# A change to a kernel

A Trainium2 kernel in raw Bass for eight cores. Each change is traced through the code before it is run; then its result is given, and at the end why.

## The inputs

The reference program's inputs, by name, type and shape, before any split over the cores:

~~~text
L0_attn_x: float32 [4, 4096, 2048]
L0_attn_Wq: float32 [2048, 2048]
L0_attn_bq: float32 [2048]
L0_attn_Wk: float32 [2048, 2048]
L0_attn_bk: float32 [2048]
L0_attn_Wv: float32 [2048, 2048]
L0_attn_bv: float32 [2048]
L0_attn_Wo: float32 [2048, 2048]
L0_attn_bo: float32 [2048]
L0_ffn_ln_w: float32 [2048]
L0_ffn_ln_b: float32 [2048]
L0_ffn_W1: float32 [8192, 2048]
L0_ffn_b1: float32 [8192]
L0_ffn_W2: float32 [2048, 8192]
L0_ffn_b2: float32 [2048]
~~~

## The kernel

This version passes the check below. Parts that the changes do not touch are left out, as marked.

~~~python
import math
import numpy as np
import concourse.bass as bass
import concourse.mybir as mybir
F32 = mybir.dt.float32
BF16 = mybir.dt.bfloat16
I32 = mybir.dt.int32
I16 = mybir.dt.int16
AF = mybir.ActivationFunctionType
ALU = mybir.AluOpType
AX = mybir.AxisListType
B, S, E, H, D = 4, 4096, 2048, 16, 128
F1 = 8192
T = 2048
KT = E // 128
INVSQ = 1.0 / math.sqrt(D)
EPS = 1e-5
QCLAMP = 2.0 ** -40
EXPMASK = 0x7F800000
INVBASE = 254 << 23
EXPMASK16 = 0x7F80
INVBASE16 = 254 << 7
MAGIC = 12582912.0
PRECLIP = 127.4
RSQ_SEED = 0x5F3759DF
SQ_SEED = 0x1FBD1DF5
GUARD = 1.06
UNITS = ([("V", g, 0) for g in range(4)]
         + [(k, g, 0) for g in range(4) for k in ("K", "Q")]
         + [("V", 0, 1)] + [("K", g, 1) for g in range(4)] + [("V", g, 1) for g in range(1, 4)])
PERIODS = [(u, b) for b in range(4) for u in (0, 1)]
for _u in range(2, len(UNITS)):
    PERIODS += [(_u, b) for b in (range(4) if UNITS[_u][2] == 0 else range(4, 8))]
NP_ = len(PERIODS)
NE = 4 * NP_
USLOT = [0, 1, 2] + [k % 2 for k in range(len(UNITS) - 3)]
UUSE = [sum(1 for w in range(u) if USLOT[w] == USLOT[u]) for u in range(len(UNITS))]
ULAST = [max(p for p in range(NP_) if PERIODS[p][0] == u) for u in range(len(UNITS))]
NQ = 128
def period_of(kind, g, b):
    u = UNITS.index((kind, g, 0 if b < 4 else 1))
    return PERIODS.index((u, b))
def pe_order():
    tiles = {}
    for p, (u, b) in enumerate(PERIODS):
        if u == 0:
            tiles[("before", p)] = range(4 * b, 4 * b + 4)
        if u in (2, 3):
            tiles[("after", p)] = [16 + (u - 2) * 4 + b]
        if u == 11:
            tiles[("after", p)] = [24 + 2 * b, 25 + 2 * b]
    due = None
    for p, (u, b) in enumerate(PERIODS):
        for i in tiles.get(("before", p), ()):
            yield ("T", i)
        for s in range(4):
            yield ("E", 4 * p + s)
            if s == 1 and due is not None:
                yield ("N", due)
                due = None
        if UNITS[u][0] != "V":
            due = p
        for i in tiles.get(("after", p), ()):
            yield ("T", i)
ORDER = list(pe_order())
QAFTER = {}
def _spread():
    slack, done = 0.0, 0
    first = 4 * ULAST[2] + 3
    for n, (what, i) in enumerate(ORDER):
        if what == "E":
            slack += 4.2 - (0.0 if UNITS[PERIODS[i // 4][0]][0] == "V" else 2.9)
            if i < first:
                slack = 0.0
        elif what == "T":
            slack -= 3.7
        elif what == "N":
            slack -= 0.8
        while slack >= 9.2 and done < NQ:
            QAFTER[n] = QAFTER.get(n, 0) + 1
            done += 1
            slack -= 9.2
    return done
QA = _spread()
F1_ORDER = [("F1", 0, 0), ("F1", 0, 1), ("F1", 1, 0), ("F2", 0), ("F1", 1, 1), ("F1", 2, 0), ("F2", 1),
            ("F1", 2, 1), ("F1", 3, 0), ("F2", 2), ("F1", 3, 1), ("F2", 3)]
HALVES = [x[1:] for x in F1_ORDER if x[0] == "F1"]
GSLOT = {(0, 0): 0, (0, 1): 1, (1, 0): 2, (1, 1): 0, (2, 0): 1, (2, 1): 2, (3, 0): 0, (3, 1): 1}
def build():
    nc = bass.Bass("TRN2", target_bir_lowering=False)
    sems = {}
    def sem(name):
        if name not in sems:
            sems[name] = nc.alloc_semaphore(name)
        return sems[name]
    def din(name, shape, dtype=F32):
        return nc.dram_tensor(name, shape, dtype, kind="ExternalInput").ap()
# ... lines 98 to 112 left out
    lnb_t = din("lnb_t", [128, E])
    cosT = din("cosT", [128, S])
    ssT = din("ssT", [128, S])
    eye = din("eye", [128, 128])
    outT = nc.dram_tensor("outT", [KT, 128, T], F32, kind="ExternalOutput").ap()
    def dtmp(name, shape, dtype):
        return nc.dram_tensor(name, shape, dtype, kind="Internal").ap()
# ... lines 120 to 125 left out
    w1q = dtmp("w1q", [64, 128, KT * 128], BF16)
    w2q = dtmp("w2q", [KT, 128, 64 * 128], BF16)
    acc_h = dtmp("acc_h", [KT, 128, T], F32)
    nm_h = dtmp("nm_h", [4, 48], F32)
    base = 16512
    top = [base]
    def const(name, shape, dtype):
        size = int(np.prod(shape[1:])) * (2 if dtype in (BF16, I16) else 4)
        t = nc.alloc_sbuf_tensor_at(name, shape, dtype, offset=top[0])
        top[0] += (size + 31) // 32 * 32
        return t
    ident = const("ident", [128, 128], BF16)
    ones = const("ones", [128, 128], BF16)
    bq_s = const("bq_s", [128, H], F32)
    bk_s = const("bk_s", [128, H], F32)
    bv_s = const("bv_s", [128, H], BF16)
    bo_s = const("bo_s", [128, KT], F32)
    b1_s = const("b1_s", [128, 64], F32)
    b2_s = const("b2_s", [128, KT], F32)
    boe = const("boe", [128, KT], F32)
    cneg = const("cneg", [128, H], F32)
    nmax = const("nmax", [128, 48], F32)
    kqm = const("kqm", [128, 2, H], F32)
    bst = const("bst", [128, 2, 4, 6], F32)
    stt = const("stt", [128, 2, 16], F32)
    qam = const("qam", [128, 64], F32)
    qsc = const("qsc", [128, 64], F32)
    qiv = const("qiv", [128, 64], F32)
    pam = const("pam", [128, 128], BF16)
    psc = const("psc", [128, 128], BF16)
    piv = const("piv", [128, 128], BF16)
    R0 = (top[0] + 63) // 64 * 64
    KB = 1024
    def at(name, shape, dtype, kb):
        return nc.alloc_sbuf_tensor_at(name, shape, dtype, offset=R0 + int(kb * KB))
    xnt = at("xnt", [128, 6, KT, 512], BF16, 0)
    wsl = [at("w_a", [128, KT, 512], BF16, 96), at("w_b", [128, KT, 512], BF16, 112),
           at("w_c", [128, KT, 512], BF16, 128)]
    qin = at("qin", [128, 2, 2048], F32, 128)
    qout = at("qout", [128, 32, 128], BF16, 144)
    xb = at("xb", [128, 2, E], F32, 152)
    xnb = at("xnb", [128, 2, E], BF16, 168)
    stage = at("stage", [128, 2, 4, 512], BF16, 176)
    sq = at("sq", [128, 4, 512], BF16, 184)
    t1 = at("t1", [128, 2, 512], F32, 188)
    t2 = at("t2", [128, 2, 512], F32, 192)
    nall = at("nall", [128, 4, 48], F32, 184)
    cosb = at("cosb", [128, T], BF16, 196)
    ssb = at("ssb", [128, T], BF16, 200)
    av = at("av", [128, H, T], BF16, 0)
    wos = [at("wo_a", [128, KT, 512], BF16, 64), at("wo_b", [128, KT, 512], BF16, 188)]
    kts = [at("kt_a", [128, S], BF16, 152), at("kt_b", [128, S], BF16, 80)]
    qts = [at("qt_a", [128, T], BF16, 160), at("qt_b", [128, T], BF16, 88)]
    vhs = [at("vh_a", [128, 32, D], BF16, 164), at("vh_b", [128, 32, D], BF16, 92)]
    pt = at("pt", [128, 6, 1024], BF16, 100)
    rec = at("rec", [128, 2, 512], F32, 112)
    xp = at("xp", [128, 2, E], BF16, 116)
    hb = at("hb", [128, E], BF16, 124)
    hf32 = at("hf32", [128, E], F32, 176)
    xq = at("xq", [128, E], BF16, 184)
    lnw = at("lnw", [128, E], F32, 188)
    lnb = at("lnb", [128, E], F32, 196)
    xtt = at("xtt", [128, 4, 512], F32, 168)
    acs = at("acs", [128, 2, 512], F32, 176)
    gsl = [at(f"g_{i}", [128, 32, 512], BF16, 32 * i) for i in range(3)]
    xlt = [at("xlt_a", [128, KT, 512], BF16, 96), at("xlt_b", [128, KT, 512], BF16, 168)]
    w1t = at("w1t", [128, 6, KT, 128], BF16, 112)
    w2t = at("w2t", [128, 2, 64, 128], BF16, 136)
    g1 = at("g1", [128, 2, 2, 512], BF16, 184)
    xft = at("xft", [128, 2, 512], BF16, 188)
    acl = at("acl", [128, 2, 512], F32, 190)
    h2 = at("h2", [128, 2, 512], BF16, 194)
    fo = at("fo", [128, 512], BF16, 196)
    ob = at("ob", [128, 2, 512], F32, 198)
    psum = nc.alloc_psum_tensor("psum", [128, 8, 512], F32)
    def bk(i):
        return psum[:, i, :]
    def tp_half(n):
        return psum[:, 5 + n % 2, :].bitcast(BF16)
    def v_evict_count(e):
        a = sum(1 for x in range(e + 1) if UNITS[PERIODS[x // 4][0]][0] == "V")
        return a, e + 1 - a
    EV = [v_evict_count(e) for e in range(NE)]
    def is_v(e):
        return UNITS[PERIODS[e // 4][0]][0] == "V"
    def wait_evicted(eng, e):
        if is_v(e):
            eng.wait_ge(sem("s_vev"), EV[e][0])
        else:
            eng.wait_ge(sem("v_rope"), EV[e][1])
    def wait_stored(eng, p):
        eng.wait_ge(sem(f"st_done{p % 2}"), 16 * (p // 2 + 1))
    NORMS = [i for what, i in ORDER if what == "N"]
    NCOL = {}
    for p in range(NP_):
        kind, g, _ = UNITS[PERIODS[p][0]]
        if kind == "K":
            NCOL[p] = g * 8 + PERIODS[p][1]
        elif kind == "Q":
            NCOL[p] = 32 + g * 4 + PERIODS[p][1]
    def bcast_mid(a2d, n, m):
        return bass.AP(a2d.tensor, a2d.offset, [a2d.ap[0], [0, n], [1, m]])
    def bcast_in(a2d, n, m):
        return bass.AP(a2d.tensor, a2d.offset, [a2d.ap[0], [1, n], [0, m]])
    NQK = sum(1 for e in range(NE) if not is_v(e))
    with nc.Block() as blk:
        @blk.gpsimd
        def _(g):
            g.memset(ones[:], 1.0).then_inc(sem("g_ones"), 1)
            g.dma_start(ident[:], eye).then_inc(sem("c_id"), 16)
            def load_unit(u):
                kind, grp, _ = UNITS[u]
                src = {"V": wv_u, "K": wk_u, "Q": wq_u}[kind]
                s = USLOT[u]
                for k4 in range(4):
                    g.dma_start(wsl[s][:, 4 * k4:4 * k4 + 4, :],
                                src[grp, :, k4 * 2048:(k4 + 1) * 2048]).then_inc(sem(f"w_ld{s}"), 16)
            load_unit(0)
            for dst, src, name in ((bq_s, bqT, "c_bq"), (bk_s, bkT, "c_bk"), (bv_s, bvT, "c_bv"),
                                   (bo_s, boT, "c_bo"), (b1_s, b1T, "c_b1"), (b2_s, b2T, "c_b2")):
                g.dma_start(dst[:], src).then_inc(sem(name), 16)
            load_unit(1)
            load_unit(2)
            g.dma_start(cosb[:], cosT[:, 0:T]).then_inc(sem("c_cos"), 16)
            g.dma_start(ssb[:], ssT[:, 0:T]).then_inc(sem("c_ss"), 16)
            for u in range(3, len(UNITS)):
                prev = max(w for w in range(u) if USLOT[w] == USLOT[u])
                g.wait_ge(sem("t_e"), 4 * ULAST[prev] + 4)
                load_unit(u)
                if u == 12:
                    g.wait_ge(sem("v_rope"), EV[4 * ULAST[11] + 3][1])
                    g.dma_start(cosb[:], cosT[:, T:S]).then_inc(sem("c_cos"), 16)
                    g.dma_start(ssb[:], ssT[:, T:S]).then_inc(sem("c_ss"), 16)
            g.wait_ge(sem("v_nm"), len(NORMS))
            for j in range(4):
                g.dma_start(nm_h[j:j + 1, :], nmax[32 * j:32 * j + 1, :]).then_inc(sem("nm_st"), 16)
            g.wait_ge(sem("nm_st"), 64)
            nsrc = bass.AP(nm_h.tensor, nm_h.offset, [[0, 128], [1, 192]])
            g.dma_start(nall[:].rearrange("p a b -> p (a b)"), nsrc).then_inc(sem("nm_ld"), 16)
            def load_wo(wu):
                for k4 in range(4):
                    g.dma_start(wos[wu % 2][:, 4 * k4:4 * k4 + 4, :],
                                wo_u[wu, :, k4 * 2048:(k4 + 1) * 2048]).then_inc(sem(f"wo_ld{wu % 2}"), 16)
            g.wait_ge(sem("t_e"), NE)
            load_wo(0)
            g.wait_ge(sem("v_prep"), 16)
            load_wo(1)
            for wu in (2, 3):
                g.wait_ge(sem("t_c"), 16 * (wu - 1))
                load_wo(wu)
            g.wait_ge(sem("v_c"), 64)
            for r in range(64 + 1):
                if r < 64:
                    tb, et = r // 16, r % 16
                    tok = slice(tb * 512, (tb + 1) * 512)
                    if r == 0:
                        for p in range(2):
                            g.wait_ge(sem(f"ac_st{p}"), 16 * 32)
                        g.wait_ge(sem("xnt_st"), 16 * 4)
                    if r >= 2:
                        g.wait_ge(sem("v_out"), r - 1)
                    g.dma_start(xft[:, r % 2, :], xnT_h[et, :, tok]).then_inc(sem(f"xf_ld{r % 2}"), 16)
                    g.dma_start(acl[:, r % 2, :], acc_h[et, :, tok]).then_inc(sem(f"ac_ld{r % 2}"), 16)
                if r >= 1:
                    q = r - 1
                    g.wait_ge(sem("v_out"), q + 1)
                    g.dma_start(outT[q % 16, :, (q // 16) * 512:(q // 16 + 1) * 512],
                                ob[:, q % 2, :]).then_inc(sem(f"o_st{q % 2}"), 16)
            for p in range(2):
                g.wait_ge(sem(f"o_st{p}"), 16 * 32)
        @blk.sync
        def _(sy):
            def load_x(i):
                if i >= 2:
                    sy.wait_ge(sem("s_xn"), i - 1)
                sy.dma_start(xb[:, i % 2, :], xs[i * 128:(i + 1) * 128, :]).then_inc(sem(f"x_ld{i % 2}"), 16)
            def chunk_src(c):
                src = w1h if c < 64 else w2h
                c = c % 64
                return src[c // 2, :, (c % 2) * 2048:(c % 2 + 1) * 2048]
            def load_q(c):
                if c >= NQ:
                    return
                if c < 2:
                    sy.wait_ge(sem("t_e"), 4 * ULAST[2] + 4)
                sy.dma_start(qin[:, c % 2, :], chunk_src(c)).then_inc(sem(f"q_ld{c % 2}"), 16)
            def after_q(c):
                sy.wait_ge(sem("v_q"), c + 1)
                if c % 2 == 1:
                    if c < 64:
                        pair = c // 2
                        for s in range(2):
                            dst = w1q[2 * pair + s].rearrange("(a b) x -> b a x", a=2)
                            src = qout[64 * s:64 * s + 64].rearrange("b (a x) o -> b a (x o)", a=2)
                            sy.dma_start(dst, src).then_inc(sem("q_st"), 16)
                    else:
                        pair = c // 2 - 32
                        et, gg = pair // 2, pair % 2
                        sy.dma_start(w2q[et, :, gg * 4096:(gg + 1) * 4096],
                                     qout[:].rearrange("p a b -> p (a b)")).then_inc(sem("q_st"), 32)
                load_q(c + 2)
            load_x(0)
            load_x(1)
            c = 0
            first_q = False
            for n, (what, i) in enumerate(ORDER):
                if what == "T" and i + 2 < 32:
                    load_x(i + 2)
                if what == "E" and i == 4 * ULAST[2] + 3:
                    load_q(0)
                    load_q(1)
                for _ in range(QAFTER.get(n, 0)):
                    after_q(c)
                    c += 1
            def load_head(h):
                s = h % 2
                if h >= 2:
                    sy.wait_ge(sem("t_s"), 64 * (h - 1))
                grp = h // 4
                need = ([period_of("K", grp, b) for b in range(8)] + [period_of("Q", grp, b) for b in range(4)]
                        + [period_of("V", grp, b) for b in range(8)])
                for par in range(2):
                    wait_stored(sy, max(p for p in need if p % 2 == par))
                sy.dma_start(kts[s][:], k_t[h]).then_inc(sem(f"k_ld{s}"), 16)
                sy.dma_start(qts[s][:], q_t[h]).then_inc(sem(f"qh_ld{s}"), 16)
                if h >= 2:
                    sy.wait_ge(sem("t_p"), 64 * (h - 1))
                sy.dma_start(vhs[s][:].rearrange("p a b -> p (a b)"), v_h[h]).then_inc(sem(f"v_ld{s}"), 16)
            sy.wait_ge(sem("s_tp"), 64)
            sy.wait_ge(sem("xn_st0"), 16 * 8)
            sy.wait_ge(sem("xn_st1"), 16 * 8)
            load_head(0)
            sy.wait_ge(sem("t_e"), NE)
            load_head(1)
            sy.wait_ge(sem("st_done0"), 16 * (NP_ // 2))
            sy.wait_ge(sem("st_done1"), 16 * (NP_ // 2))
            sy.wait_ge(sem("v_st"), NQK)
            sy.dma_start(lnw[:], lnw_t).then_inc(sem("c_lnw"), 16)
            sy.dma_start(lnb[:], lnb_t).then_inc(sem("c_lnb"), 16)
            def load_p(m):
                if m >= 2:
                    sy.wait_ge(sem("v_prep"), m - 1)
                sy.dma_start(xp[:, m % 2, :], xn_h[m * 128:(m + 1) * 128, :]).then_inc(sem(f"p_ld{m % 2}"), 16)
            load_p(0)
            load_p(1)
            for gq in range(64):
                if gq % 4 == 0 and 4 <= gq and gq // 4 + 1 < H:
                    load_head(gq // 4 + 1)
                if gq % 4 == 1 and gq // 4 < 16:
                    m = gq // 4
                    sy.wait_ge(sem("v_prep"), m + 1)
                    sy.dma_start(xlq_h[m * 128:(m + 1) * 128, :], xq[:]).then_inc(sem("xlq_st"), 16)
                    if m + 2 < 16:
                        load_p(m + 2)
                if c < NQ:
                    after_q(c)
                    c += 1
                    if gq % 4 == 3 and c < NQ:
                        after_q(c)
                        c += 1
            def load_xlt(tb):
                if tb == 1:
                    sy.wait_ge(sem("v_c"), 64)
                    sy.wait_ge(sem("ac_st0"), 16 * 32)
                    sy.wait_ge(sem("ac_st1"), 16 * 32)
                if tb >= 2:
                    sy.wait_ge(sem("t_f"), 64 * (tb - 1))
                for kt in range(KT):
                    sy.dma_start(xlt[tb % 2][:, kt, :],
                                 xlq_h[tb * 512:(tb + 1) * 512, kt * 128:(kt + 1) * 128],
                                 transpose=True).then_inc(sem(f"xl_ld{tb % 2}"), 16)
            def load_w1(f):
                t_, a = HALVES[f // 32]
                ot = a * 32 + f % 32
                if f >= 6:
                    sy.wait_ge(sem("t_f"), f - 5)
                sy.dma_start(w1t[:, f % 6].rearrange("p a b -> p (a b)"),
                             w1q[ot]).then_inc(sem(f"w1_ld{f % 6}"), 16)
            def load_w2(r):
                if r >= 2:
                    sy.wait_ge(sem("t_r"), r - 1)
                sy.dma_start(w2t[:, r % 2].rearrange("p a b -> p (a b)"),
                             w2q[r % 16]).then_inc(sem(f"w2_ld{r % 2}"), 16)
            def load_xt(n):
                wu, tb, e4 = n // 16, (n // 4) % 4, n % 4
                if n >= 4:
                    sy.wait_ge(sem("v_c"), n - 3)
                sy.dma_start(xtt[:, n % 4, :],
                             xT[wu * 4 + e4, :, tb * 512:(tb + 1) * 512]).then_inc(sem(f"xt_ld{n % 4}"), 16)
# ... lines 415 to 427 left out
            for step in F1_ORDER:
                if step[0] == "F1":
                    if step[2] == 1 and step[1] >= 1 and step[1] + 1 < 4:
                        pass
                    for _ in range(32):
# ... lines 433 to 442 left out
        def _(t):
            t.wait_ge(sem("c_id"), 16)
            t.wait_ge(sem("g_ones"), 1)
            ntp = 0
            for what, i in ORDER:
                if what == "T":
                    t.wait_ge(sem("s_xn"), i + 1)
                    for hf in range(2):
# ... lines 451 to 457 left out
                        ntp += 1
                elif what == "N":
                    k = NORMS.index(i)
                    t.wait_ge(sem("s_sq"), 4 * (k + 1))
# ... lines 462 to 466 left out
                else:
# ... lines 468 to 476 left out
                    for kt in range(KT):
# ... lines 478 to 480 left out
                        else:
                            mm = t.matmul(bk(e % 5), w[:, kt, s4 * 128:(s4 + 1) * 128], xnt[:, b % 6, kt, :],
                                          start=(kt == 0), stop=(kt == KT - 1))
                    mm.then_inc(sem("t_e"), 1)
            for e in range(NE - 5, NE):
                wait_evicted(t, e)
            for gp in range(1024 + 2):
# ... lines 488 to 499 left out
                if gp >= 2:
                    gv = gp - 2
                    gq, h, i = gv // 16, gv // 64, gv % 16
                    if gv % 64 == 0:
                        t.wait_ge(sem(f"v_ld{h % 2}"), 16 * (h // 2 + 1))
                    if i == 0 and gq >= 2:
                        t.wait_ge(sem("v_av"), gq - 1)
                    t.wait_ge(sem("s_p"), gv + 1)
# ... lines 508 to 517 left out
            for wu in range(4):
# ... lines 519 to 529 left out
                for tb in range(4):
                    for e4 in range(4):
                        n = wu * 16 + tb * 4 + e4
                        if n < 4:
                            t.wait_ge(sem("s_p"), 1024)
                        elif n < 6:
                            t.wait_ge(sem("v_av"), 64)
                        if wu == 0:
# ... lines 538 to 545 left out
            RING = [6, 7, 4, 5, 0, 1, 2, 3]
            ev = []
            f = r = 0
            def wait_bank(n):
                if n < 2:
                    t.wait_ge(sem("v_boe"), 3 + n)
                elif n < 8:
                    t.wait_ge(sem("v_c"), 59 + n - 2)
                else:
                    kind, k = ev[n - 8]
                    t.wait_ge(sem("s_e1" if kind == "F1" else "s_e2"), k + 1)
            for step in F1_ORDER:
                if step[0] == "F1":
                    tb = step[1]
                    t.wait_ge(sem(f"xl_ld{tb % 2}"), 256 * (tb // 2 + 1))
                    for _ in range(32):
# ... lines 562 to 567 left out
                        mm.then_inc(sem("t_f"), 1)
                        ev.append(("F1", f))
                        f += 1
                else:
# ... lines 572 to 574 left out
                    for et in range(16):
# ... lines 576 to 582 left out
                        mm.then_inc(sem("t_r"), 1)
                        ev.append(("F2", r))
                        r += 1
        @blk.scalar
        def _(sc):
            def normalize(i):
                sc.wait_ge(sem("v_ln"), i + 1)
                if i >= 2:
                    sc.wait_ge(sem("t_tp"), 2 * (i - 1))
                    if i - 2 < 16:
                        sc.wait_ge(sem(f"xn_st{i % 2}"), 16 * ((i - 2) // 2 + 1))
                sc.activation(xnb[:, i % 2, :], xb[:, i % 2, :], AF.Identity,
                              bias=stt[:, i % 2, 7:8], scale=stt[:, i % 2, 4:5]).then_inc(sem("s_xn"), 1)
                if i < 16:
                    sc.wait_ge(sem("s_xn"), i + 1)
                    sc.dma_start(xn_h[i * 128:(i + 1) * 128, :], xnb[:, i % 2, :]).then_inc(sem(f"xn_st{i % 2}"), 16)
            def square(e, k):
                sc.wait_ge(sem("v_st"), k + 1)
                if k % 4 == 0 and k >= 4:
                    sc.wait_ge(sem("t_n"), k // 4)
                p = e // 4
                sc.activation(sq[:, k % 4, :], stage[:, p % 2, e % 4, :], AF.Square).then_inc(sem("s_sq"), 1)
                if e % 4 == 3:
                    kind, grp, _ = UNITS[PERIODS[p][0]]
                    b = PERIODS[p][1]
                    dst = (k_t if kind == "K" else q_t)[4 * grp:4 * grp + 4, :, b * 512:(b + 1) * 512]
                    sc.dma_start(dst.rearrange("h d t -> d h t"),
                                 stage[:, p % 2]).then_inc(sem(f"st_done{p % 2}"), 16)
            normalize(0)
            normalize(1)
            ntp = nv = nk = 0
            late = []
            for what, i in ORDER:
                if what == "T":
                    b = i // 4
                    for hf in range(2):
                        sc.wait_ge(sem("t_tp"), ntp + 1)
                        if b >= 6 and i % 4 == 0 and hf == 0:
                            last = max(p for p in range(NP_) if PERIODS[p][1] == b - 6)
                            sc.wait_ge(sem("t_e"), 4 * last + 4)
                            if b - 6 < 4:
                                sc.wait_ge(sem("xnt_st"), 16 * (b - 5))
# ... lines 625 to 627 left out
                        ntp += 1
                    if i % 4 == 3 and b < 4:
                        sc.wait_ge(sem("s_tp"), ntp)
                        if b >= 1:
# ... lines 632 to 634 left out
                    if i + 2 < 32:
                        normalize(i + 2)
                elif what == "E":
                    e = i
                    if late:
                        square(late.pop(), nk)
                        nk += 1
                    if is_v(e):
                        p = e // 4
                        sc.wait_ge(sem("t_e"), e + 1)
                        if e % 4 == 0 and p >= 2:
                            wait_stored(sc, p - 2)
                        sc.activation(stage[:, p % 2, :, (e % 4) * 128:(e % 4 + 1) * 128],
                                      bk(e % 5).rearrange("p (a d) -> p a d", d=128),
                                      AF.Copy).then_inc(sem("s_vev"), 1)
                        nv += 1
                        if e % 4 == 3:
# ... lines 652 to 654 left out
                            sc.dma_start(v_h[4 * grp:4 * grp + 4, :, b * 512:(b + 1) * 512].rearrange("h p x -> p h x"),
                                         stage[:, p % 2]).then_inc(sem(f"st_done{p % 2}"), 16)
                    else:
                        late.append(e)
            assert not late
            sc.wait_ge(sem("v_cn"), 1)
            for gp in range(1024):
# ... lines 662 to 664 left out
                    sc.wait_ge(sem("t_p"), gp - 5)
                sc.activation(pt[:, gp % 6, :], psum[:, 2 * (gp % 2):2 * (gp % 2) + 2, :].rearrange("p a b -> p (a b)"),
                              AF.Exp, bias=cneg[:, h:h + 1], scale=INVSQ).then_inc(sem("s_p"), 1)
            for n in range(64):
                wu, tb, e4 = n // 16, (n // 4) % 4, n % 4
                sc.wait_ge(sem("v_c"), n + 1)
                sc.dma_start(acc_h[wu * 4 + e4, :, tb * 512:(tb + 1) * 512],
                             acs[:, n % 2, :]).then_inc(sem(f"ac_st{n % 2}"), 16)
            RING = [6, 7, 4, 5, 0, 1, 2, 3]
            sc.wait_ge(sem("c_b1"), 16)
            sc.wait_ge(sem("c_b2"), 16)
            n = f = r = 0
            for step in F1_ORDER:
                if step[0] == "F1":
                    half = step[1:]
                    hidx = HALVES.index(half)
                    gs = gsl[GSLOT[half]]
                    before = [x for x in HALVES[:hidx] if GSLOT[x] == GSLOT[half]]
                    for j in range(32):
                        pr = (f // 2) % 2
                        sc.wait_ge(sem("t_f"), f + 1)
                        ot = half[1] * 32 + j
                        sc.activation(g1[:, pr, f % 2, :], bk(RING[n % 8]), AF.Identity,
                                      bias=b1_s[:, ot:ot + 1]).then_inc(sem("s_e1"), 1)
                        f += 1
                        n += 1
                        if j % 2 == 1:
                            if j == 1 and before:
                                sc.wait_ge(sem("t_r"), 16 * (before[-1][0] + 1))
                            sc.wait_ge(sem("s_e1"), f)
                            sc.activation(gs[:, j - 1:j + 1, :].rearrange("p a t -> p (a t)"),
                                          g1[:, pr].rearrange("p a t -> p (a t)"),
                                          AF.Gelu_apprx_tanh).then_inc(sem("s_g"), 1)
                else:
                    for et in range(16):
                        sc.wait_ge(sem("t_r"), r + 1)
                        if r >= 2:
                            sc.wait_ge(sem("v_out"), r - 1)
                        sc.activation(h2[:, r % 2, :], bk(RING[n % 8]), AF.Identity,
                                      bias=b2_s[:, et:et + 1]).then_inc(sem("s_e2"), 1)
                        r += 1
                        n += 1
        @blk.vector
        def _(v):
            own = [0]
            def mark(ins):
                ins.then_inc(sem("v_own"), 1)
                own[0] += 1
            def mine():
                v.wait_ge(sem("v_own"), own[0])
            def rstd(st_, var):
                mark(v.tensor_scalar(st_[:, 2:3], var, EPS, None, ALU.add))
                mark(v.tensor_scalar(st_[:, 3:4], var, EPS, -0.5, ALU.add, ALU.mult))
                mine()
                mark(v.tensor_single_scalar(st_[:, 5:6].bitcast(I32), st_[:, 2:3].bitcast(I32), 1,
                                            ALU.logical_shift_right))
                mine()
                mark(v.tensor_scalar(st_[:, 4:5].bitcast(I32), st_[:, 5:6].bitcast(I32), -1, RSQ_SEED,
                                     ALU.mult, ALU.add))
                for _ in range(3):
                    mine()
                    mark(v.scalar_tensor_tensor(st_[:, 6:7], st_[:, 4:5], st_[:, 3:4], st_[:, 4:5],
                                                ALU.mult, ALU.mult))
                    mine()
                    mark(v.scalar_tensor_tensor(st_[:, 4:5], st_[:, 6:7], 1.5, st_[:, 4:5], ALU.add, ALU.mult))
                mine()
            def stats(x, k):
                for j in range(4):
                    ins = v.bn_stats(bst[:, k, j, :], x[:, j * 512:(j + 1) * 512])
                mark(ins)
                mine()
                mark(v.bn_aggr(stt[:, k, 0:2], bst[:, k].rearrange("p a b -> p (a b)")))
                mine()
                rstd(stt[:, k], stt[:, k, 1:2])
            def layernorm(i):
                k = i % 2
                v.wait_ge(sem(f"x_ld{k}"), 16 * (i // 2 + 1))
                stats(xb[:, k, :], k)
                v.scalar_tensor_tensor(stt[:, k, 7:8], stt[:, k, 0:1], -1.0, stt[:, k, 4:5],
                                       ALU.mult, ALU.mult).then_inc(sem("v_ln"), 1)
            def quant(c):
                k = c % 2
                x = qin[:, k, :]
                x3 = x.rearrange("p (j o) -> p j o", o=64)
                v.wait_ge(sem(f"q_ld{k}"), 16 * (c // 2 + 1))
                mark(v.tensor_reduce(qam[:], x.rearrange("p (j o) -> p o j", o=64), AX.X, ALU.max,
                                     apply_absolute_value=True))
                mine()
                mark(v.tensor_single_scalar(qsc[:].bitcast(I32), qam[:].bitcast(I32), EXPMASK, ALU.bitwise_and))
                mine()
                mark(v.tensor_scalar(qsc[:], qsc[:], QCLAMP, 2.0 ** -6, ALU.max, ALU.mult))
                mine()
                mark(v.tensor_scalar(qiv[:].bitcast(I32), qsc[:].bitcast(I32), -1, INVBASE, ALU.mult, ALU.add))
                mine()
                mark(v.tensor_tensor(x3, x3, bcast_mid(qiv[:], 32, 64), ALU.mult))
                mine()
                mark(v.tensor_scalar(x, x, PRECLIP, MAGIC, ALU.min, ALU.add))
                mine()
                if k == 0 and c >= 2:
                    v.wait_ge(sem("q_st"), 32 * (c // 2))
                v.scalar_tensor_tensor(qout[:, :, k * 64:(k + 1) * 64], x3, MAGIC, bcast_mid(qsc[:], 32, 64),
                                       ALU.subtract, ALU.mult).then_inc(sem("v_q"), 1)
            def rope_products(e, nr):
                p = e // 4
                kind, grp, _ = UNITS[PERIODS[p][0]]
                h = 4 * grp + e % 4
                b = PERIODS[p][1] % 4
                cols = slice(b * 512, (b + 1) * 512)
                bias = bk_s if kind == "K" else bq_s
                ps = bk(e % 5)
                v.wait_ge(sem("t_e"), e + 1)
                if nr % 2 == 0 and nr == 0:
                    for name in ("c_bq", "c_bk"):
                        v.wait_ge(sem(name), 16)
                half = 1 if PERIODS[p][1] >= 4 else 0
                v.wait_ge(sem("c_cos"), 16 * (half + 1))
                v.wait_ge(sem("c_ss"), 16 * (half + 1))
                k = nr % 2
                if nr >= 2:
                    v.wait_ge(sem("v_st"), nr - 1)
                v.scalar_tensor_tensor(t1[:, k, :], ps, bias[:, h:h + 1], cosb[:, cols], ALU.add, ALU.mult)
                v.scalar_tensor_tensor(t2[0:64, k, :], psum[64:128, e % 5, :], bias[64:128, h:h + 1],
                                       ssb[64:128, cols], ALU.add, ALU.mult)
                v.scalar_tensor_tensor(t2[64:128, k, :], psum[0:64, e % 5, :], bias[0:64, h:h + 1],
                                       ssb[0:64, cols], ALU.add, ALU.mult).then_inc(sem("v_rope"), 1)
            def rope_sum(e, nr):
                p = e // 4
                v.wait_ge(sem("v_rope"), nr + 1)
                if e % 4 == 0 and p >= 2:
                    wait_stored(v, p - 2)
                v.tensor_tensor(stage[:, p % 2, e % 4, :], t1[:, nr % 2, :], t2[:, nr % 2, :],
                                ALU.add).then_inc(sem("v_st"), 1)
            layernorm(0)
            layernorm(1)
            nr = c = 0
            held = None
            for n, (what, i) in enumerate(ORDER):
                if what == "T":
                    if i + 2 < 32:
                        layernorm(i + 2)
                elif what == "E" and not is_v(i):
                    rope_products(i, nr)
                    if held is not None:
                        rope_sum(held, nr - 1)
                    held = i
                    nr += 1
                elif what == "E" and held is not None:
                    rope_sum(held, nr - 1)
                    held = None
                elif what == "N":
                    k = NORMS.index(i)
                    v.wait_ge(sem("t_n"), k + 1)
                    col = NCOL[i]
                    v.tensor_reduce(nmax[:, col:col + 1], bk(7), AX.X, ALU.max).then_inc(sem("v_nm"), 1)
                for _ in range(QAFTER.get(n, 0)):
                    quant(c)
                    c += 1
            v.wait_ge(sem("nm_ld"), 16)
            for a in range(4):
                mark(v.tensor_reduce(kqm[:, 0].rearrange("p (g a) -> p a g", a=4)[:, a, :],
                                     nall[:, a, 0:32].rearrange("p (g b) -> p g b", b=8), AX.X, ALU.max))
                mark(v.tensor_reduce(kqm[:, 1].rearrange("p (g a) -> p a g", a=4)[:, a, :],
                                     nall[:, a, 32:48].rearrange("p (g b) -> p g b", b=4), AX.X, ALU.max))
            mine()
            mark(v.tensor_tensor(kqm[:, 0], kqm[:, 0], kqm[:, 1], ALU.mult))
            mine()
            mark(v.tensor_single_scalar(kqm[:, 1].bitcast(I32), kqm[:, 0].bitcast(I32), 1, ALU.logical_shift_right))
            mine()
            mark(v.tensor_scalar(kqm[:, 0].bitcast(I32), kqm[:, 1].bitcast(I32), 1, SQ_SEED, ALU.mult, ALU.add))
            mine()
            v.tensor_scalar(cneg[:], kqm[:, 0], -INVSQ * GUARD, None, ALU.mult).then_inc(sem("v_cn"), 1)
            def prep(m):
                k = m % 2
                x = xp[:, k, :]
                v.wait_ge(sem(f"p_ld{k}"), 16 * (m // 2 + 1))
                if m == 0:
                    v.wait_ge(sem("c_lnw"), 16)
                    v.wait_ge(sem("c_lnb"), 16)
                stats(x, k)
                mark(v.scalar_tensor_tensor(stt[:, k, 7:8], stt[:, k, 0:1], -1.0, stt[:, k, 4:5],
                                            ALU.mult, ALU.mult))
                mine()
                mark(v.tensor_scalar(hf32[:], x, stt[:, k, 4:5], stt[:, k, 7:8], ALU.mult, ALU.add))
                mine()
                mark(v.tensor_tensor(hf32[:], hf32[:], lnw[:], ALU.mult))
                mine()
                mark(v.tensor_tensor(hb[:], hf32[:], lnb[:], ALU.add))
                mine()
                hb3 = hb[:].rearrange("p (b j) -> p b j", j=32)
                mark(v.tensor_reduce(pam[:, 0:64], hb3, AX.X, ALU.max, apply_absolute_value=True))
                mine()
                mark(v.tensor_single_scalar(psc[:, 0:64].bitcast(I16), pam[:, 0:64].bitcast(I16), EXPMASK16,
                                            ALU.bitwise_and))
                mine()
                mark(v.tensor_scalar(psc[:, 0:64], psc[:, 0:64], QCLAMP, 2.0 ** -6, ALU.max, ALU.mult))
                mine()
                mark(v.tensor_scalar(piv[:, 0:64].bitcast(I16), psc[:, 0:64].bitcast(I16), -1, INVBASE16,
                                     ALU.mult, ALU.add))
                mine()
                mark(v.tensor_tensor(hb3, hb3, bcast_in(piv[:, 0:64], 64, 32), ALU.mult))
                mine()
                mark(v.tensor_scalar(hb[:], hb[:], MAGIC, MAGIC, ALU.add, ALU.subtract))
                mine()
                mark(v.tensor_scalar(hb[:], hb[:], 127.0, None, ALU.min))
                mine()
                if m >= 1:
                    v.wait_ge(sem("xlq_st"), 16 * m)
                dst = xq[:].rearrange("p (kt a b) -> p b a kt", a=2, b=64)
                src = hb[:].rearrange("p (b a kt) -> p b a kt", a=2, kt=16)
                sc4 = bass.AP(psc[:].tensor, psc[:].offset, [psc[:].ap[0], [1, 64], [0, 2], [0, 16]])
                v.tensor_tensor(dst, src, sc4, ALU.mult).then_inc(sem("v_prep"), 1)
            for gq in range(64):
                h, qb = gq // 4, gq % 4
                v.wait_ge(sem("t_p"), 16 * (gq + 1))
                mark(v.reciprocal(rec[:, gq % 2, :], bk(6 + gq % 2)))
                mine()
                v.tensor_tensor(av[:, h, qb * 512:(qb + 1) * 512], bk(4 + gq % 2), rec[:, gq % 2, :],
                                ALU.mult).then_inc(sem("v_av"), 1)
                if gq % 4 == 1:
                    prep(gq // 4)
                if c < NQ:
                    quant(c)
                    c += 1
                    if gq % 4 == 3 and c < NQ:
                        quant(c)
                        c += 1
            assert c == NQ
            v.wait_ge(sem("c_bo"), 16)
            for n in range(64):
                wu, tb, e4 = n // 16, (n // 4) % 4, n % 4
                et = wu * 4 + e4
                if n % 16 == 0:
                    v.wait_ge(sem("t_bv"), wu + 1)
                    v.tensor_tensor(boe[:, wu * 4:wu * 4 + 4], psum[:, 6 + wu % 2, 0:4], bo_s[:, wu * 4:wu * 4 + 4],
                                    ALU.add).then_inc(sem("v_boe"), 1)
                    v.wait_ge(sem("v_boe"), wu + 1)
                v.wait_ge(sem("t_c"), n + 1)
                v.wait_ge(sem(f"xt_ld{n % 4}"), 16 * (n // 4 + 1))
                if n >= 2:
                    v.wait_ge(sem(f"ac_st{n % 2}"), 16 * (n // 2))
                v.scalar_tensor_tensor(acs[:, n % 2, :], bk(n % 6), boe[:, et:et + 1], xtt[:, n % 4, :],
                                       ALU.add, ALU.add).then_inc(sem("v_c"), 1)
            def gquant(hidx, quarter):
                x = gsl[GSLOT[HALVES[hidx]]][:, :, quarter * 128:(quarter + 1) * 128]
                if quarter == 0:
                    v.wait_ge(sem("s_g"), 16 * (hidx + 1))
                mark(v.tensor_reduce(pam[:], x.rearrange("p j t -> p t j"), AX.X, ALU.max,
                                     apply_absolute_value=True))
                mine()
                mark(v.tensor_single_scalar(psc[:].bitcast(I16), pam[:].bitcast(I16), EXPMASK16, ALU.bitwise_and))
                mine()
                mark(v.tensor_scalar(psc[:], psc[:], QCLAMP, 2.0 ** -6, ALU.max, ALU.mult))
                mine()
                mark(v.tensor_scalar(piv[:].bitcast(I16), psc[:].bitcast(I16), -1, INVBASE16, ALU.mult, ALU.add))
                mine()
                mark(v.tensor_tensor(x, x, bcast_mid(piv[:], 32, 128), ALU.mult))
                mine()
                mark(v.tensor_scalar(x, x, MAGIC, MAGIC, ALU.add, ALU.subtract))
                mine()
                mark(v.tensor_scalar(x, x, 127.0, None, ALU.min))
                mine()
                v.tensor_tensor(x, x, bcast_mid(psc[:], 32, 128), ALU.mult).then_inc(sem("v_gq"), 1)
            def epilogue(r):
                v.wait_ge(sem("s_e2"), r + 1)
                v.wait_ge(sem(f"xf_ld{r % 2}"), 16 * (r // 2 + 1))
                if r >= 1:
                    v.wait_ge(sem("v_out"), r)
                mark(v.tensor_tensor(fo[:], xft[:, r % 2, :], h2[:, r % 2, :], ALU.add))
                mine()
                v.wait_ge(sem(f"ac_ld{r % 2}"), 16 * (r // 2 + 1))
                if r >= 2:
                    v.wait_ge(sem(f"o_st{r % 2}"), 16 * (r // 2))
                v.tensor_tensor(ob[:, r % 2, :], fo[:], acl[:, r % 2, :], ALU.add).then_inc(sem("v_out"), 1)
            waiting = []
            hidx = r = 0
            for step in F1_ORDER:
# ... lines 941 to 945 left out
                else:
                    need = max(HALVES.index((step[1], a)) for a in range(2))
                    while waiting and waiting[0][0] <= need:
                        gquant(*waiting.pop(0))
                    for et in range(16):
# ... lines 951 to 955 left out
_ROPE_BASE = 10000.0
def _rope_tables():
    inv_freq = 1.0 / _ROPE_BASE ** (np.arange(0, D, 2, dtype=np.float32) / D)
    pos = np.arange(S, dtype=np.float32)
    freqs = np.outer(pos, inv_freq)
    emb = np.concatenate([freqs, freqs], axis=-1)
    cos = np.cos(emb).astype(np.float32)
    sin = np.sin(emb).astype(np.float32)
    ss = np.concatenate([sin[:, :64], -sin[:, 64:]], axis=1)
    return cos, ss
def _units(w):
    return np.ascontiguousarray(w.T.reshape(KT, 128, 4, 512).transpose(2, 1, 0, 3).reshape(4, 128, KT * 512))
def _cols(b):
    return np.ascontiguousarray(b.reshape(-1, 128).T)
def _stage(inputs, core, shared, cos, ss):
    b, h = core // 2, core % 2
    x = inputs["L0_attn_x"]
    perm = np.concatenate([np.arange(h * T, (h + 1) * T), np.arange((1 - h) * T, (2 - h) * T)])
    d = dict(shared)
    d["xs"] = np.ascontiguousarray(x[b][perm])
    d["xT"] = np.ascontiguousarray(x[b, h * T:(h + 1) * T].T.reshape(KT, 128, T))
    d["cosT"] = np.ascontiguousarray(cos[perm].T)
    d["ssT"] = np.ascontiguousarray(ss[perm].T)
    return d
def kernel(**inputs):
# ... lines 981 to 1013 left out
~~~

## The check

Each version is built for the chip and then run in the instruction-level simulator with its race detector on. The run must end, and the outputs must be finite and agree with the reference within bounds. A version can fail by a data race, a semaphore race, a deadlock, NaN or inf, wrong values, a read of memory that it has not written, or a refusal by the build. The simulator fills memory that was never written with NaN and refuses most reads of bytes that still belong to an earlier tile.

## Change 1, to the kernel above

~~~diff
--- before.py
+++ after.py
@@ -248,14 +248,29 @@
             load_unit(2)
             g.dma_start(cosb[:], cosT[:, 0:T]).then_inc(sem("c_cos"), 16)
             g.dma_start(ssb[:], ssT[:, 0:T]).then_inc(sem("c_ss"), 16)
+            def rope_sum(e, nr):
+                p = e // 4
+                g.wait_ge(sem("v_rope"), nr + 1)
+                if e % 4 == 0 and p >= 2:
+                    wait_stored(g, p - 2)
+                g.tensor_tensor(stage[:, p % 2, e % 4, :], t1[:, nr % 2, :], t2[:, nr % 2, :],
+                                ALU.add).then_inc(sem("v_st"), 1)
+            after = {}
             for u in range(3, len(UNITS)):
                 prev = max(w for w in range(u) if USLOT[w] == USLOT[u])
-                g.wait_ge(sem("t_e"), 4 * ULAST[prev] + 4)
-                load_unit(u)
-                if u == 12:
-                    g.wait_ge(sem("v_rope"), EV[4 * ULAST[11] + 3][1])
-                    g.dma_start(cosb[:], cosT[:, T:S]).then_inc(sem("c_cos"), 16)
-                    g.dma_start(ssb[:], ssT[:, T:S]).then_inc(sem("c_ss"), 16)
+                after.setdefault(4 * ULAST[prev] + 3, []).append(u)
+            nr = 0
+            for e in range(NE):
+                if not is_v(e):
+                    rope_sum(e, nr)
+                    nr += 1
+                for u in after.get(e, ()):
+                    g.wait_ge(sem("t_e"), e + 1)
+                    load_unit(u)
+                    if u == 12:
+                        g.wait_ge(sem("v_rope"), EV[4 * ULAST[11] + 3][1])
+                        g.dma_start(cosb[:], cosT[:, T:S]).then_inc(sem("c_cos"), 16)
+                        g.dma_start(ssb[:], ssT[:, T:S]).then_inc(sem("c_ss"), 16)
             g.wait_ge(sem("v_nm"), len(NORMS))
             for j in range(4):
                 g.dma_start(nm_h[j:j + 1, :], nmax[32 * j:32 * j + 1, :]).then_inc(sem("nm_st"), 16)
@@ -787,30 +802,16 @@
                                        ssb[64:128, cols], ALU.add, ALU.mult)
                 v.scalar_tensor_tensor(t2[64:128, k, :], psum[0:64, e % 5, :], bias[0:64, h:h + 1],
                                        ssb[0:64, cols], ALU.add, ALU.mult).then_inc(sem("v_rope"), 1)
-            def rope_sum(e, nr):
-                p = e // 4
-                v.wait_ge(sem("v_rope"), nr + 1)
-                if e % 4 == 0 and p >= 2:
-                    wait_stored(v, p - 2)
-                v.tensor_tensor(stage[:, p % 2, e % 4, :], t1[:, nr % 2, :], t2[:, nr % 2, :],
-                                ALU.add).then_inc(sem("v_st"), 1)
             layernorm(0)
             layernorm(1)
             nr = c = 0
-            held = None
             for n, (what, i) in enumerate(ORDER):
                 if what == "T":
                     if i + 2 < 32:
                         layernorm(i + 2)
                 elif what == "E" and not is_v(i):
                     rope_products(i, nr)
-                    if held is not None:
-                        rope_sum(held, nr - 1)
-                    held = i
                     nr += 1
-                elif what == "E" and held is not None:
-                    rope_sum(held, nr - 1)
-                    held = None
                 elif what == "N":
                     k = NORMS.index(i)
                     v.wait_ge(sem("t_n"), k + 1)
~~~

### Trace

1. The diff, hunk by hunk.
 - Hunk 1a (gpsimd block): a new `rope_sum` on `g` reads `t1`, `t2`, writes `stage`, waits `v_rope` and `st_done{p%2}`, increments `v_st`.
 - Hunk 1b: `after` maps an eviction index to the units to load behind it. The unit-load loop becomes a loop over `e in range(NE)`, with sums interleaved. The `u == 12` cos/sin reload keeps its wait on `v_rope`.
 - Hunk 2 (vector block): `rope_sum`, `held` and both call sites go. `rope_products` stays, including its `v_st` wait.

2. Indices. `UNITS` has 4 V units (0-3), then K and Q alternating (4-11), V (12), four K (13-16) and three V (17-19). `PERIODS` gives units 0 and 1 periods 0-7 interleaved, so ULAST[0]=6 and ULAST[1]=7. From unit 2 on, each unit takes four periods while it is in the first half: ULAST[2]=11, ULAST[3]=15, ULAST[4]=19, ULAST[10]=43, ULAST[11]=47. `USLOT[u]` is `(u-3)%2` for u≥3. Unit 12 has slot 1, as has unit 10, so its `prev` is 10.

3. Operands of the moved instruction. `t1` and `t2` are fp32 in SBUF, `stage` is bf16 in SBUF, and all span 128 partitions with 512 elements. The Trainium skill's GPSIMD page allows a `tensor_tensor` there and forbids PSUM; no PSUM operand appears. PSUM is read by `rope_products`, which stays on the vector engine. This part is legal.

4. Are `t1`/`t2` ordered between the two engines? The sum waits `v_rope >= nr+1`, and that increment sits on the last of the three product instructions. The first two products are earlier on the strict-FIFO vector queue. In the other direction, product nr rewrites slot `nr % 2` only after `v.wait_ge(sem("v_st"), nr - 1)`, which means sums 0 to nr-2 are complete, and sum nr-2 is the last reader of that slot. Both directions close, and `v_st` now has one incrementing engine.

5. Is `stage` safe against its earlier readers? `wait_stored(g, p - 2)` covers the store DMA. The squares by ScalarE also read the slot: for a K or Q period p-2, the vector queue passes `v.wait_ge(sem("t_n"), k + 1)` for that period at the second eviction of p-1, before any product of p. The matmuls behind `t_n` wait `s_sq` at 4*(k+1). The sum of p waits for a product of p, so the order carries over to gpsimd. For a V period the scalar writer precedes the store DMA, which is waited on. Lines of that store are partly left out, but the printed DMA increments `st_done`.

6. First trips of the new loop. `after[27]=[3]`, `after[31]=[4]`, `after[63]=[5]`, `after[79]=[6]`. For e=0 to 63 no sum is issued (units 0-3 are V). Unit 3 loads after `t_e >= 28`, unit 4 after 32, unit 5 after 64. Then e=64 has nr=0: wait `v_rope >= 1`, sum, `v_st` 1. Next e=65: `v_rope >= 2`. Product 2 needs `v_st >= 1`, already produced by sum 0. The exchange runs with the vector engine at most two products ahead of the sums.

7. Does the later position of the loads block TensorE in the middle? Load 6 stands behind the sum of e=79, whose product needs only `t_e >= 80`. TensorE needs unit 6 only at e=96 (period 24). In between, unit 5 (e=80 to 95) is already loaded. Sums depend on products, products on `t_e` and on earlier sums, so nothing in the chain needs load 6. It proceeds likewise for units 7 to 11: load u stands behind the last sum of u-2, with a whole unit in hand.

8. Now u=12. Its key is 4*ULAST[10]+3 = 4*43+3 = 175, so at e=175 the queue holds: the sum of e=175, `g.wait_ge(sem("t_e"), 176)`, `load_unit(12)`, then `g.wait_ge(sem("v_rope"), EV[4 * ULAST[11] + 3][1])`. The index is 4*47+3 = 191. Evictions 0 to 191 contain 16 V periods (units 0-3), thus 64 V evictions; the second component is 192-64 = 128. The wait asks for `v_rope >= 128`, that is, all products of units 4 to 11.

9. How many sums precede that wait on the gpsimd queue? Units 4 to 10 are seven units of 16, so 112 sums: nr 0 to 111. The sums for e=176 to 191 (nr 112 to 127) stand behind it, in later trips of the `e` loop. Can `v_rope` reach 128 without them?

10. On the vector side, product nr waits `v_st >= nr-1`:
 - nr=112 (e=176): needs 111, available.
 - nr=113 (e=177): needs 112, available.
 - nr=114 (e=178): needs 113, which only sum 112 can supply.
 
 Sum 112 is on gpsimd behind the wait for 128. `v_rope` therefore stops at 114. The `v_st` increment now occurs at one place only, the gpsimd `rope_sum`, since hunk 2 removes the vector one. GpSimd waits for the vector engine and the vector engine for GpSimd.

11. Could anything else release it? `v_rope` is incremented only in `rope_products`. In the version before, the sums ran on the vector queue itself between products, so the gpsimd wait held up nothing needed for it. Here the same wait heads off the 16 sums that it depends on. TensorE then stalls too once its five eviction banks fill, as e=178 is never evicted. The cycle holds whatever the timing.

12. Remaining places. The tail waits (`v_nm`, `v_st >= NQK` on sync) come after this point and cannot be met. The removal of `held` drops no other wait: `v_rope` and `st_done` waits moved with the sum. Sums and loads before e=175 showed no race, and no uninitialised byte is read, since `t1`/`t2` are written before `v_rope` rises.

13. Weighing. The earlier orderings of `t1`, `t2` and `stage` close by `v_rope`, `v_st`, `st_done` and `t_n`. The cos/sin reload at u=12 is a certain cycle on every schedule: gpsimd needs `v_rope` 128, which stops at 114 because product 114 needs a sum queued behind that wait. The forecast is a deadlock in the first-half Q unit 11, before any output is written.

Verdict before the run: it deadlocks (chance of passing: 2 in 100).

### Result

The version deadlocked.

~~~text
DeadlockException: Deadlock detected!
simulate(): machine quiescent with 5 timeline(s) still parked — deadlock:
  Core 0: PL waits for DVE, DVE waits for PL.
  Core 0: PL is stuck at I-437 (EventSemaphore, just before kernel.py:272): v_rope (Sem114) is 114 and must be >= 128. DVE I-35067 (TensorScalarPtr, kernel.py:803) would add 1, but comes 3 instructions after I-35064, where DVE is stuck; 77 more instructions would add to it.
  Core 0: DVE is stuck at I-35064 (EventSemaphore, just before kernel.py:800): v_st (Sem116) is 112 and must be >= 113. PL I-442 (TensorTensor, kernel.py:256) would add 1, but comes 5 instructions after I-437, where PL is stuck; 79 more instructions would add to it.
  Core 0: ACT is stuck at I-28612 (EventSemaphore, just before kernel.py:619): v_st (Sem116) is 112 and must be >= 113. PL I-442 (TensorTensor, kernel.py:256) would add 1, but comes 5 instructions after I-437, where PL is stuck; 79 more instructions would add to it.
  Core 0: SP is stuck at I-1122 (EventSemaphore, just before kernel.py:316): s_xn (Sem138) is 26 and must be >= 27. ACT I-28627 (Activation, kernel.py:609) would add 1, but comes 15 instructions after I-28612, where ACT is stuck; 5 more instructions would add to it.
  Core 0: PE is stuck at I-6492 (EventSemaphore, just before kernel.py:471): s_tp (Sem143) is 48 and must be >= 49. ACT I-28622 (Activation, kernel.py:640) would add 1, but comes 10 instructions after I-28612, where ACT is stuck; 15 more instructions would add to it.
~~~

## Trying a fix

Steps 8 to 10 found this fault: PL's wait for `v_rope` 128 stands at 114, DVE's wait for `v_st` 113 at 112, and sum 112 is behind PL's wait. The reload must follow sum 127; unit 13's load, keyed at e=191, is that place.

~~~diff
--- before.py
+++ after.py
@@ -268,5 +268,5 @@
                     g.wait_ge(sem("t_e"), e + 1)
                     load_unit(u)
-                    if u == 12:
+                    if u == 13:
                         g.wait_ge(sem("v_rope"), EV[4 * ULAST[11] + 3][1])
                         g.dma_start(cosb[:], cosT[:, T:S]).then_inc(sem("c_cos"), 16)
~~~

`prev` of unit 13 is 11, so the reload follows sum 127, which already waits for `v_rope` 128. It still precedes e=208, the first product needing the second half of the tables, and unit 12 is V. Unit 12's load keeps its place behind e=175. The remaining risk is a second fault hidden so far: a hazard on `stage` or `t1`, or other rounding of the GpSimd sum. The printed waits appear to close the hazards. Chance of passing: 88 in 100.

The patched version passed the check.

The run confirms that the reload is safe behind the sum of e=191; the patched version was not run on a chip. The patch cures the fault and keeps every sum on GpSimd. "The reload must follow sum 127" is too strong: product 127 asks for `v_st >= 126`, so the wait could follow sum 125. The reload now stands behind unit 13's load; its own branch after the sum would have avoided that.

## Why change 1 failed

The rule that decides the case comes from the code and the message: a queue must not wait for a count that needs its own later instruction. Before the change the sums sat on the vector queue between the products, so the gpsimd wait held none of them back.

A chip would hang too (not run): the Trainium skill's page on debugging hangs names unsatisfiable semaphore waits as a cause.

The trace in hindsight. The forecast of a deadlock was right, and by the real cause; steps 8 to 10 decided it.

Step 11 is false where it says TensorE "stalls too once its five eviction banks fill". PE is parked on `s_tp`, 48 of 49, a count that ACT's activation I-28622 would raise, and ACT is itself parked on `v_st`. PE had no need to reach e=183, the next user of the bank of e=178. Step 11 also overcounts in "the 16 sums that it depends on": the last product that the wait needs is 127, so the wait depends on 14 of the 16 sums behind it (nr 112 to 125). The cycle is unaffected by either slip.

Step 5 leans on an increment of `t_n` in left-out lines. The patched version, which differs only in the placement of the reload, supports the closures of steps 4, 5 and 7.

To carry over. When compute is moved onto a queue that already holds waits, check for each such wait whether the count it asks for depends, directly or through waits on other engines, on an instruction queued behind it; here the link was the vector engine's buffer-reuse wait.
